# A change to a kernel

A Trainium2 kernel in raw Bass. Each change is traced through the code before it is run; then its result is given, and at the end why.

## The inputs

The reference program's inputs, by name, type and shape:

~~~text
L0_attn_hidden_states: float32 [2, 1024, 256]
L0_attn_Wx: float32 [128, 256]
L0_attn_bx: float32 [128]
L0_attn_Wz: float32 [512, 256]
L0_attn_bz: float32 [512]
L0_attn_conv_w: float32 [512, 1, 4]
L0_attn_conv_b: float32 [512]
L0_attn_WB: float32 [128, 256]
L0_attn_WC: float32 [512, 256]
L0_attn_Wdt_down: float32 [128, 256]
L0_attn_Wdt: float32 [512, 128]
L0_attn_bdt: float32 [512]
L0_attn_A_log: float32 [512, 16]
L0_attn_D: float32 [512]
L0_attn_Wout: float32 [256, 512]
L0_attn_bout: float32 [256]
L0_ffn_gate_kernel: float32 [256, 8]
L0_ffn_w0_kernel: float32 [8, 256, 512]
L0_ffn_w1_kernel: float32 [8, 256, 512]
L0_ffn_wo_kernel: float32 [8, 512, 256]
L0_c: float32 [2, 256]
L0_wmod: float32 [256, 1536]
~~~

## The kernel

This version passes the check below. Parts that the changes do not touch are left out, as marked.

~~~python
import itertools
from contextlib import ExitStack
import numpy as np
import concourse.bass as bass
from concourse import mybir
F32 = mybir.dt.float32
BF16 = mybir.dt.bfloat16
U32 = mybir.dt.uint32
I32 = mybir.dt.int32
ALU = mybir.AluOpType
ACT = mybir.ActivationFunctionType
AX = mybir.AxisListType
P = 128
NB = 2
L = 1024
# ... lines 16 to 20 left out
NE = 8
MLP = 512
T = NB * L
NT = T // P
# ... lines 25 to 27 left out
HF = 512
# ... lines 29 to 41 left out
NS = (2 * T - NE) // P + NE
EPS = 1e-5
XW = DM + 5
BX, CB, BDT, DD, BZ, CW, AL = 0, CH, 2 * CH, 3 * CH, 4 * CH, 5 * CH, 5 * CH + CH * DC
NCOL = AL + DIN // BLK
CI8, CIS, CYW, CTRI = P, P + NE, P + NE + NS, P + NE + NS + 2 * P - BLK
SPAIRS = (NS - 3) // 2
RT = T + P
# ... lines 50 to 55 stand in the diff
    with ctx:
        def sb(name, shape, dt=F32):
            return ctx.enter_context(nc.sbuf_tensor(name, shape, dt))
        def sem(name):
            return ctx.enter_context(nc.semaphore(name))
        xs_dram = nc.dram_tensor("expert_in_scratch", (XR, XW), F32, kind="Internal").ap()
# ... lines 62 to 66 left out
        PS = ctx.enter_context(nc.psum_tensor("PS", [P, 8, HF], F32))
        x_tok = sb("x_tok", [P, NT, DM])
        hT = sb("hT", [P, KD, T])
        uT = sb("uT", [P, NB * CH, L])
        col = sb("col", [P, NCOL])
        bdt2 = sb("bdt2", [P, CH])
        bx_rows = sb("bx_rows", [P, 1])
        acol = sb("acol", [P, CH, DS])
        negA = sb("negA", [P, NB, CH * DS])
        state_rows = sb("state_rows", [P, HB * DS])
        ident = sb("ident", [P, P])
        iota8 = sb("iota8", [P, NE])
# ... lines 79 to 85 stand in the diff
        grow = sb("grow", [P, NB, 4, DM])
        gate_sb = sb("gate_sb", [P, KD, NE])
        wz_sb = sb("wz_sb", [P, KD, DIN])
        wout_sb = sb("wout_sb", [P, CH, DM])
        wout0 = sb("wout0", [P, CH, DM])
        w12 = sb("w12", [P, 4, NT])
        posu = sb("posu", [P, 2, NT], U32)
        etab = sb("etab", [P, NS], I32)
        rtab = sb("rtab", [P, NS], I32)
        ef = sb("ef", [P, NS])
        wsel = sb("wsel", [P, NS])
        wtab = sb("wtab", [P, NS])
        btab = sb("btab", [P, NS])
        ptab = sb("ptab", [P, NS], U32)
        nhalf = sb("nhalf", [P, NT])
        spread = sb("spread", [P, L])
        stat = sb("stat", [P, NT, 6])
        mv = sb("mv", [P, NT, 2])
        rstd = sb("rstd", [P, NT])
        Y = sb("Y", [P, NB * CH * L])
        POOL = 2 * NE * KD * MLP + NT * XW
        pool = sb("pool", [P, POOL])
        def carve(area, size):
            at = [0]
            def take(n, dt=F32):
                words = n if dt is not BF16 else n // 2
                a = area[:, at[0]:at[0] + words]
                at[0] += words
                assert at[0] <= size, at[0]
                return a if dt is F32 else a.bitcast(dt)
            return take
        take = carve(Y, NB * CH * L)
# ... lines 118 to 131 left out
        take = carve(pool, POOL)
# ... lines 133 to 149 left out
        take = carve(pool, POOL)
# ... lines 151 to 158 left out
        take = carve(pool, POOL)
        w0_sb = take(NE * KD * MLP).rearrange("p (e k n) -> p e k n", e=NE, k=KD)
        w1_sb = take(NE * KD * MLP).rearrange("p (e k n) -> p e k n", e=NE, k=KD)
        h2row = take(NT * XW).rearrange("p (t n) -> p t n", t=NT)
        take = carve(hT[:, :, :].rearrange("p k n -> p (k n)"), KD * T)
        x2n = take(TQ * DM).rearrange("p (r n) -> p r n", r=TQ)
        h2s = take(2 * KD * P).rearrange("p (r k n) -> p r k n", r=2, k=KD)
        top8 = take(NT * 8).rearrange("p (t n) -> p t n", t=NT)
        i8 = take(NT * 8, U32).rearrange("p (t n) -> p t n", t=NT)
        idx2 = take(NT * 2).rearrange("p (q i t) -> p q i t", q=NQ, i=2)
        lgt = take(NT * NE).rearrange("p (t n) -> p t n", t=NT)
        oh = take(2 * NT * NE).rearrange("p (q i t n) -> p q i t n", q=NQ, i=2, t=TQ)
        ohp = take(2 * NT * NE).rearrange("p (q i t n) -> p q i t n", q=NQ, i=2, t=TQ)
        ohs = take(NT * NE, BF16).rearrange("p (t n) -> p t n", t=NT)
        sums = take(NQ * NE, BF16).rearrange("p (q n) -> p q n", q=NQ)
        gsum = take(NQ * NE).rearrange("p (q n) -> p q n", q=NQ)
        tri = take(P, BF16)
        ones = take(P, BF16)
        onef = take(NE)
        e_rows = take(NE)
        place = take(NT * NE).rearrange("p (t n) -> p t n", t=NT)
        posf = take(2 * NT).rearrange("p (q i t) -> p q i t", q=NQ, i=2)
        cnt = take(NE)
# ... lines 182 to 189 stand in the diff
        xgT = take(2 * KD * P).rearrange("p (r k n) -> p r k n", r=2, k=KD)
        sil = take(2 * MLP).rearrange("p (r n) -> p r n", r=2)
        inter = take(2 * MLP).rearrange("p (r n) -> p r n", r=2)
        intT = take(2 * MLP).rearrange("p (r k n) -> p r k n", r=2, k=KM)
        yo = take(2 * DM).rearrange("p (r n) -> p r n", r=2)
        gsel = take(2 * DM).rearrange("p (r n) -> p r n", r=2)
        x_in, small_in, w_in, sels_in = [sem(f"x_in{q}") for q in range(4)], sem("small_in"), sem("w_in"), sem("sels_in")
        cT_in, ident_in, wmod_col_in, wmod_row_in, wa_in, wC_in = (sem(n) for n in ("cT_in", "ident_in", "wmod_col_in", "wmod_row_in", "wa_in", "wC_in"))
        silu_c, mod_mm, mod_step, rows_out, grow_in = (sem(n) for n in ("silu_c", "mod_mm", "mod_step", "rows_out", "grow_in"))
        col_done, zero_done, nhalf_done = sem("col_done"), sem("zero_done"), sem("nhalf_done")
        acol_mm, acol_turned, acol_out, acol_in = (sem(n) for n in ("acol_mm", "acol_turned", "acol_out", "acol_in"))
        stat_done, aggr_done, rstd_done = sem("stat_done"), sem("aggr_done"), sem("rstd_done")
        xn_done, turned, h_done = sem("xn_done"), sem("turned"), sem("h_done")
        six_mm, six_copied, x_mm, dt_mm, C_mm, C_copied = (sem(n) for n in ("six_mm", "six_copied", "x_mm", "dt_mm", "C_mm", "C_copied"))
        bx_in, heads_done, conv_by_done, w_conv_mm, w_conv_done = (
            sem(n) for n in ("bx_in", "heads_done", "conv_by_done", "w_conv_mm", "w_conv_done"))
        xpad_done, u_done, conv_mm, taps_in = sem("xpad_done"), sem("u_done"), sem("conv_mm"), [sem("taps_in0"), sem("taps_in1")]
        sp_abs, sp_exp, sp_w, sp_ln, sp_k, sp_sub, sp_min = (
            sem(n) for n in ("sp_abs", "sp_exp", "sp_w", "sp_ln", "sp_k", "sp_sub", "sp_min"))
        dt_free, delta_done, du_made = sem("dt_free"), sem("delta_done"), sem("du_made")
        du_out, du_in = [sem("du_out0"), sem("du_out1")], [sem("du_in0"), sem("du_in1")]
        B_hi, B_rest, B_mid, B_lo = (sem(n) for n in ("B_hi", "B_rest", "B_mid", "B_lo"))
        B_out, C_out = sem("B_out"), [sem("C_out0"), sem("C_out1")]
        c_over, passed = sem("c_over"), sem("passed")
        sel_done, stk_free = sem("sel_done"), sem("stk_free")
        stk_in, crep_in = [sem("stk_in0"), sem("stk_in1")], [sem(f"crep_in{h}") for h in range(RC)]
        brep_mm, exp_done, dbu_done, ud_done = sem("brep_mm"), sem("exp_done"), sem("dbu_done"), sem("ud_done")
        spread_in, shared_done = sem("spread_in"), sem("shared_done")
        scan_done, prod_done, ysum_done, yev_done = sem("scan_done"), sem("prod_done"), sem("ysum_done"), sem("yev_done")
        d_done, zero_rows, xs_zeroed, z_mm, sz_done = (sem(n) for n in ("d_done", "zero_rows", "xs_zeroed", "z_mm", "sz_done"))
        folded, gated, bout_done = (sem(n) for n in ("folded", "gated", "bout_done"))
        regated = sem("regated")
        o_mm, x2_step, stat2_done, aggr2_done, rstd2_done, centred = (
            sem(n) for n in ("o_mm", "x2_step", "stat2_done", "aggr2_done", "rstd2_done", "centred"))
# ... lines 224 to 236 stand in the diff
            return k - shared_to(k)
        def shared_to(k):
            return sum(j < k for j in SHARED)
        def pair(bank):
            return PS[:, bank:bank + 2, :].rearrange("p a n -> p (a n)")
# ... lines 242 to 245 left out
        def _(sp):
# ... lines 247 to 269 left out
            for r in range(2):
                sp.sem_inc(C_out[r], 16)
                sp.sem_inc(taps_in[r], 16)
            sp.sem_inc(B_out, 16 * CH)
# ... lines 274 to 278 left out
            sp.dma_start(grow[:, :, :, :].rearrange("p b i n -> p (b i n)"),
                         rows_dram.rearrange("b n -> (b n)").unsqueeze(0).broadcast_to([P, NB * 4 * DM])).then_inc(grow_in, 16)
# ... lines 281 to 308 left out
            for landed, n in [(B_out, CH * (1 + NB) - 1)] + [(o, NB * CH // 2) for o in C_out]:
                sp.wait_ge(landed, 16 * (1 + n))
            sp.sem_inc(stk_free, 1)
            sp.wait_ge(zero_rows, 4)
            sp.dma_start(xs_dram[NE * RT:XR, :].rearrange("(n p) c -> p n c", p=P),
                         zrow[:, :].unsqueeze(1).broadcast_to([P, 8, XW])).then_inc(xs_zeroed, 16)
            sp.sem_inc(prod_done, RC)
            def B_of(g2, r):
                sp.dma_start(stk[0:PARTS * 32, r, :],
                             B_dram[bass.ds(g2 * 2 + r, 1)].rearrange("g a i n -> (g a i) n")).then_inc(stk_in[r], 16)
            def du_of(g2, r):
                sp.dma_start(du[:, r, :], du_dram[bass.ds(g2 * 2 + r, 1)].rearrange("g p n -> (g p) n")).then_inc(du_in[r], 16)
            def w0_of(e):
                sp.wait_ge(exp_done, DS * (e + 1))
                sp.dma_start(w0_sb[:, e], w0[e].rearrange("(k p) n -> p k n", p=P)).then_inc(w01_in, 16)
            def C_of(g2, last):
                for r in range(2):
                    for k in range(DS):
                        sp.wait_ge(prod_done, g2 * (2 * DS) + (r * DS + k + 1))
                        sp.dma_start(crep[:, k % RC, :],
                                     C_dram.rearrange("(h s) n -> h s n", s=DS)[bass.ds((g2 * 2 + r) * HC, HC), k, :]
                                     .unsqueeze(0).broadcast_to([DS, HC, L])).then_inc(crep_in[k % RC], 16)
# ... lines 331 to 344 left out
            with sp.Fori(0, NG // 2 - 1) as g2:
# ... lines 346 to 350 left out
            for e in range(NE):
                sp.dma_start(w1_sb[:, e], w1[e].rearrange("(k p) n -> p k n", p=P)).then_inc(w01_in, 16)
            sp.wait_ge(gated, NG)
            for e in range(NE):
                sp.dma_start(wo_sb[:, e], wo[e].rearrange("(k p) n -> p k n", p=P)).then_inc(wo_in, 16)
            for q in range(NQ):
# ... lines 357 to 376 stand in the diff
                    sp.sem_inc(passed, 1)
                    sp.wait_ge(meta_done, s2 * 8 + 4 * (r + 1))
                    rows_in(first, r)
            sp.wait_ge(xT_mm, NS - 2)
            sp.wait_ge(meta_done, 4 * (NS - 2))
            rows_in(row_of(NS - 1), 0)
        @block.tensor
        def _(pe):
            pe.wait_ge(wmod_col_in, 16)
            pe.wait_ge(silu_c, 1)
            for j in range(2 * KD):
                for k in range(KD):
                    m = pe.matmul(PS[:, 0, NB * j:NB * j + NB], wmod_sb[:, k, P * j:P * j + P], sc[:, k, :],
# ... lines 390 to 393 left out
            pe.transpose(PS[0:DIN // BLK, 1, 0:P], col[:, AL:NCOL], ident[:, :]).then_inc(acol_mm, 1)
            pe.wait_ge(conv_by_done, 1)
            for c in range(CH):
                m = pe.transpose(PS[:, 2, P * c:P * c + P], conv_by[:, c, :], ident[:, :])
# ... lines 398 to 400 left out
            for half in range(2):
                for k in range(KD):
                    m = pe.matmul(PS[0:NB, 3 - 2 * half, :], sc[:, k, :], wmod_sb[:, k, HF * (half + 1):HF * (half + 2)],
# ... lines 404 to 417 left out
            pe.sem_inc(C_copied, 1)
            pe.sem_inc(dt_free, 1)
            pe.sem_inc(u_done, 2)
            pe.sem_inc(conv_mm, 2)
# ... lines 422 to 478 left out
            pe.sem_inc(sz_done, 2)
# ... lines 480 to 487 left out
            pe.sem_inc(dbu_done, 1)
            pe.sem_inc(yev_done, 1)
            def front(g2, r, k):
# ... lines 491 to 501 left out
                if k == DS - 1:
                    pe.wait_ge(brep_mm, n)
                    pe.sem_inc(stk_free, 1)
# ... lines 505 to 517 left out
            def outward_y(t):
# ... lines 519 to 526 left out
                if t >= 4:
                    pe.wait_ge(x2_step, t - 3)
# ... lines 529 to 531 left out
                m.then_inc(o_mm, 1)
# ... lines 533 to 547 left out
            with pe.Fori(0, NG // 2 - 1) as g2:
                blocks_of(g2, False)
            blocks_of(NG // 2 - 1, True)
            def turn_h2(t):
# ... lines 552 to 554 left out
                for k in range(KD):
                    m = pe.transpose(PS[:, 4 + t % 2, P * k:P * k + P], h2row[:, t, P * k:P * k + P], ident[:, :])
                m.then_inc(h2_mm, 1)
            def logits(t):
                q, i = t // TQ, t % TQ
                pe.wait_ge(h2_done, t + 1)
                if q >= 2 and i == 0:
                    pe.wait_ge(rank_read, q - 1)
                for k in range(KD):
                    m = pe.matmul(PS[:, 6 + q % 2, NE * i:NE * i + NE], h2s[:, t % 2, k, :], gate_sb[:, k, :],
                                  start=k == 0, stop=k == KD - 1)
# ... lines 566 to 572 stand in the diff
                        parts.append((ones, sums[:, q, :]))
                    if i < TQ:
                        parts.append((tri, ohs[:, TQ * q + i, :]))
                    for n, (w, rhs) in enumerate(parts):
                        m = pe.matmul(to, w, rhs, start=n == 0, stop=n == len(parts) - 1)
                m.then_inc(rank_mm, 1)
            for t in range(TQ - 1, 2 * TQ):
                outward_y(t)
            for q in range(NQ):
                first = TQ * q
                turn_h2(first)
                for t in range(first + 1, first + TQ):
                    turn_h2(t)
                    logits(t - 1)
                logits(first + TQ - 1)
                if q < NQ - 2:
                    outward_y(first + 2 * TQ)
                ranks(q)
# ... lines 591 to 597 stand in the diff
                for k in range(KD):
                    m = pe.transpose(PS[:, 0, P * k:P * k + P], xg[:, r, P * k:P * k + P], ident[:, :])
# ... lines 600 to 607 stand in the diff
                    for k in range(KD):
                        m = pe.matmul(PS[:, bank, :], xgT[:, r, k, :],
                                      w[:, bass.ds(e, 1), k, :].rearrange("p e n -> p (e n)"), start=k == 0, stop=k == KD - 1)
                    m.then_inc(ready, 1)
            def turn_inter(s2, r):
                pe.wait_ge(inter_done, s2 * 2 + (r + 3))
                pe.wait_ge(iT_done, s2 * 2 + (r + 1))
                for k in range(KM):
                    m = pe.transpose(PS[:, 1, P * k:P * k + P], inter[:, r, P * k:P * k + P], ident[:, :])
                m.then_inc(iT_mm, 1)
            def outward(s2, r):
                e = expert_of(s2, r)
                pe.wait_ge(iT_done, s2 * 2 + (r + 2))
                pe.wait_ge(yo_done, s2 * 2 + (r + 1))
                for k in range(KM):
# ... lines 623 to 629 stand in the diff
            pe.sem_inc(inter_done, 2)
            pe.sem_inc(iT_done, 1)
# ... lines 632 to 638 stand in the diff
                    turn_inter(s2, r)
                    hidden(s2 + r, 1 - r)
                    outward(s2, r)
            turn(SPAIRS + 1, 0)
            turn_inter(SPAIRS, 0)
            hidden(SPAIRS, 1)
            outward(SPAIRS, 0)
            turn_inter(SPAIRS, 1)
            hidden(SPAIRS + 1, 0)
            outward(SPAIRS, 1)
            turn_inter(SPAIRS + 1, 0)
            outward(SPAIRS + 1, 0)
        @block.scalar
        def _(act):
# ... lines 653 to 663 left out
            act.dma_start(iota8[:, :], consts[:, CI8:CI8 + NE]).then_inc(small_in, 16)
            act.dma_start(iota_s[:, :], consts[:, CIS:CIS + NS]).then_inc(small_in, 16)
# ... lines 666 to 670 left out
            act.activation(w_conv, PS[:, 2, :].rearrange("p (c m) -> p c m", c=CH), ACT.Copy).then_inc(w_conv_done, 1)
# ... lines 672 to 735 left out
            def spread_rows():
                act.wait_ge(sels_in, 16)
                for j in range(HB):
                    act.activation(sel[0:PARTS * 32].rearrange("p s (b j q) -> p j s b q", j=HB, b=DS)[:, j],
                                   state_rows[0:PARTS * 32, DS * j:DS * j + DS].unsqueeze(2).unsqueeze(3)
                                   .broadcast_to([PARTS * 32, DS, DS, HC // HB]), ACT.Copy).then_inc(sel_done, 1)
# ... lines 742 to 753 left out
            act.sem_inc(scan_done, 2)
            decay = negA[:, :, :].rearrange("p b n -> p (b n)")
            def decays(g2, r, k):
                n = r * DS + k
                act.wait_ge(scan_done, g2 * (2 * DS) + (n + 1))
                act.activation(pair(2 * (k % 2)).unsqueeze(1),
                               delta[:, bass.ds(g2 * 2 + r, 1), :], ACT.Exp,
                               scale=decay[:, bass.ds(g2 * (2 * DS) + n, 1)]).then_inc(exp_done, 1)
# ... lines 762 to 764 left out
            def leave(g2, r):
                act.wait_ge(ysum_done, g2 * (2 * DS) + ((r + 1) * DS + RC))
                act.sem_inc(passed, 1)
                act.activation(uT[:, bass.ds(g2 * 2 + r, 1), :], pair(6).unsqueeze(1),
                               ACT.Copy).then_inc(yev_done, 1)
            def skip(g2, r):
                chunk = uT[:, bass.ds(g2 * 2 + r, 1), :]
                act.activation(chunk, chunk, ACT.Copy, scale=Dcol[:, bass.ds(g2 * 2 + r, 1)]).then_inc(ud_done, 1)
            def decays_of(g2, first):
                for r in range(2):
                    for k in range(DS):
# ... lines 776 to 780 left out
                        if k == LAG - 1 and not (first and r == 0):
                            leave(g2 - (1 - r), 1 - r)
            decays_of(0, True)
            with act.Fori(1, NG // 2) as g2:
                decays_of(g2, False)
            leave(NG // 2 - 1, 1)
            def take_h2(t):
# ... lines 788 to 790 left out
                act.activation(h2s[:, t % 2], PS[:, 4 + t % 2, 0:DM].rearrange("p (k n) -> p k n", k=KD), ACT.Copy).then_inc(h2_done, 1)
            def gap_exp(q):
                tiles = slice(TQ * q, TQ * q + TQ)
                act.wait_ge(gap_done, q + 1)
                act.activation(w12[:, 1, tiles], w12[:, 0, tiles], ACT.Exp).then_inc(ex_done, 1)
            for q in range(NQ):
# ... lines 797 to 803 stand in the diff
                act.activation(xgT[:, r], PS[:, 0, 0:DM].rearrange("p (k n) -> p k n", k=KD),
                               ACT.Copy).then_inc(xT_done, 1)
            def silu_h(s2, r):
# ... lines 807 to 813 stand in the diff
            silu_h(0, 0)
            with act.Fori(0, SPAIRS) as s2:
                for r in range(2):
                    take_rows(s2 + 1, r)
                    silu_h(s2 + r, 1 - r)
            take_rows(SPAIRS + 1, 0)
            silu_h(SPAIRS, 1)
            silu_h(SPAIRS + 1, 0)
        @block.vector
        def _(dve):
            dve.wait_ge(ident_by_in, 16)
            dve.tensor_reduce(heads, ident_by.rearrange("p (h i s) -> p h s i", h=HB, s=DS), AX.X, ALU.add).then_inc(heads_done, 1)
# ... lines 826 to 833 left out
            def normal_x(b):
                dve.wait_ge(rstd_done, b * 2 + 2)
                for j in range(2):
                    if b:
                        dve.wait_ge(turned, (b - 1) * 2 + (j + 1))
                    for t in range(4):
                        at = b * NTB + (4 * j + t)
                        dve.tensor_scalar(xn[:, j, t, :], x_tok[:, at, :], mv[:, at, 0:1],
                                          rstd[:, at:at + 1], ALU.subtract, ALU.mult).then_inc(xn_done, 1)
# ... lines 843 to 845 left out
            dve.tensor_tensor(conv_by.rearrange("p c (k r) -> p (c k) r", k=DC),
                              heads.rearrange("p h s -> p (h s)").unsqueeze(1).broadcast_to([P, CH * DC, HB * DS]),
                              col[:, CW:CW + CH * DC].unsqueeze(2).broadcast_to([P, CH * DC, HB * DS]), ALU.mult).then_inc(conv_by_done, 1)
# ... lines 849 to 851 left out
            dve.tensor_copy(aturn.rearrange("n (k s) -> n k s", k=BLK),
                            PS[0:DIN // BLK, 1, 0:P].rearrange("n (s k) -> n k s", k=BLK)).then_inc(acol_turned, 1)
            dve.wait_ge(mod_mm, 1)
            dve.tensor_copy(modc[:, :, :], PS[:, 0, 0:2 * KD * NB].rearrange("p (j b) -> p j b", b=NB)).then_inc(mod_step, 1)
            dve.wait_ge(mod_step, 1)
            dve.tensor_scalar(modc[:, KD:2 * KD, :], modc[:, KD:2 * KD, :], 1.0, None, ALU.add).then_inc(mod_step, 1)
# ... lines 858 to 862 left out
            dve.tensor_copy(mod_rows[:, 3, :], PS[0:NB, 3, DM:2 * DM]).then_inc(mod_step, 1)
            dve.tensor_copy(mod_rows[:, 0, :], PS[0:NB, 3, 0:DM]).then_inc(mod_step, 1)
            dve.tensor_copy(mod_rows[:, 1, :], PS[0:NB, 1, DM:2 * DM]).then_inc(mod_step, 1)
            dve.tensor_scalar(mod_rows[:, 2, :], PS[0:NB, 1, 0:DM], 1.0, None, ALU.add).then_inc(mod_step, 1)
# ... lines 867 to 869 left out
            dve.tensor_scalar(gate_tmp[:, 0], gates, 0.0, 2.0, ALU.is_ge, ALU.mult).then_inc(mod_step, 1)
            dve.scalar_tensor_tensor(gate_tmp[:, 1], gates, -1.0, gates, ALU.mult, ALU.max).then_inc(mod_step, 1)
# ... lines 872 to 874 left out
            dve.scalar_tensor_tensor(gates, gate_tmp[:, 0], -1.0, gate_tmp[:, 1], ALU.add, ALU.mult).then_inc(mod_step, 1)
            dve.memset(zrow[:, :], 0.0).then_inc(zero_rows, 1)
            dve.wait_ge(small_in, 16 * 3)
            dve.tensor_reduce(since[:, :], tri_f[:, :], AX.X, ALU.add).then_inc(zero_rows, 1)
            dve.wait_ge(zero_rows, 2)
            dve.tensor_scalar(zrow[:, DM:DM + 1], since[:, :], float(1 - P), None, ALU.add).then_inc(zero_rows, 1)
            dve.wait_ge(zero_rows, 3)
            dve.tensor_scalar(since[:, :], since[:, :], float(T + 1 - P), None, ALU.add).then_inc(zero_rows, 1)
# ... lines 883 to 885 left out
            dve.tensor_scalar(negA[:, :, :], negA[:, :, :], -1.0, None, ALU.mult).then_inc(col_done, 1)
            dve.memset(x_pad[:, 0:DC - 1], 0.0).then_inc(zero_done, 1)
            dve.tensor_scalar(bdt2[:, :], col[:, BDT:BDT + CH], 2.0, None, ALU.mult).then_inc(zero_done, 1)
            dve.wait_ge(placed_w, 2)
            dve.sem_inc(sp_min, 2)
            with dve.Fori(0, NB) as b:
                def one_plus(c):
                    dve.wait_ge(sp_exp, b * CH + (c + 1))
                    dve.tensor_scalar(spw[:, c % 2, :], spa[:, c % 2, :], 1.0, None, ALU.add).then_inc(sp_w, 1)
                def rounding(c):
                    dve.wait_ge(sp_ln, b * CH + (c + 1))
                    dve.scalar_tensor_tensor(spw[:, c % 2, :], spw[:, c % 2, :], -1.0, spa[:, c % 2, :],
                                             ALU.add, ALU.subtract).then_inc(sp_k, 1)
                def delta_of(c):
                    dve.wait_ge(sp_k, b * CH + (c + 1))
                    dve.tensor_tensor(spl[:, c % 2, :], spl[:, c % 2, :], spw[:, c % 2, :], ALU.subtract).then_inc(sp_sub, 1)
# ... lines 902 to 906 left out
                    dve.tensor_tensor(chunk, spl[:, c % 2:c % 2 + 1, :], chunk, ALU.add).then_inc(delta_done, 1)
# ... lines 908 to 916 left out
                dve.tensor_tensor(B_st, B_st, B_parts[:, 0, :], ALU.subtract).then_inc(B_rest, 1)
                one_plus(1)
                dve.wait_ge(B_mid, b + 1)
                dve.tensor_tensor(B_parts[:, 2, :], B_st, B_parts[:, 1, :], ALU.subtract).then_inc(B_lo, 1)
# ... lines 921 to 937 left out
            dve.tensor_tensor(wout0[:, :, :], wout_sb[:, :, :], ga[0].broadcast_to([P, CH, DM]), ALU.mult).then_inc(folded, 1)
            dve.wait_ge(folded, 1)
            dve.tensor_tensor(wout_sb[:, :, :], wout_sb[:, :, :], ga[1].broadcast_to([P, CH, DM]), ALU.mult).then_inc(folded, 1)
            dve.wait_ge(folded, 2)
            for b in range(NB):
                mine = x_tok[:, NTB * b:NTB * b + NTB, :]
                dve.tensor_tensor(grow[:, b, 0, :], grow[:, b, 0, :], row, ALU.mult).then_inc(bout_done, 1)
                dve.wait_ge(bout_done, 2 * b + 1)
                dve.tensor_tensor(mine, mine, ga[b].broadcast_to([P, NTB, DM]), ALU.add).then_inc(bout_done, 1)
            def drive(g2, r, k):
# ... lines 948 to 952 left out
                dve.tensor_tensor(dbu[:, owned_to(k) % 2, :], pair(4), du[:, r, :], ALU.mult).then_inc(dbu_done, 1)
            def scan(g2, r, k):
# ... lines 955 to 963 left out
                dve.tensor_tensor_scan(hst[:, k % HR, :], pair(2 * (k % 2)), driven, 0.0,
                                       ALU.mult, ALU.add).then_inc(scan_done, 1)
# ... lines 966 to 975 left out
            with dve.Fori(0, NG // 2 - 1) as g2:
# ... lines 977 to 979 left out
            def step(ins):
                ins.then_inc(route_step, 1)
                route[0] += 1
            def settled():
                dve.wait_ge(route_step, route[0])
            def route_tables():
                dve.wait_ge(ysum_done, RC + NG * DS)
                step(dve.tensor_copy(tri, tri_f[:, :]))
# ... lines 988 to 993 stand in the diff
            def measured(t):
                dve.wait_ge(x2_step, t + 1)
                dve.bn_stats(stat[:, t, :], x_tok[:, t, :]).then_inc(stat2_done, 1)
            def gathered(t):
                dve.wait_ge(stat2_done, t + 1)
                dve.bn_aggr(mv[:, t, :], stat[:, t, :]).then_inc(aggr2_done, 1)
            def centre(t):
# ... lines 1001 to 1003 left out
                dve.scalar_tensor_tensor(x2n[:, t % TQ, :], x_tok[:, t, :], mv[:, t, 0:1], grow[:, t // NTB, 2, :],
                                         ALU.subtract, ALU.mult).then_inc(centred, 1)
            def h2_of(t):
                dve.wait_ge(centred, t + 1)
                dve.wait_ge(rstd2_done, 2 * (t // TQ) + 2)
                dve.scalar_tensor_tensor(h2row[:, t, 0:DM], x2n[:, t % TQ, :], rstd[:, t:t + 1], grow[:, t // NTB, 3, :],
                                         ALU.mult, ALU.add).then_inc(h2_rows, 1)
            def pick(q):
                tiles = slice(TQ * q, TQ * q + TQ)
                dve.wait_ge(g_mm, TQ * q + TQ)
                step(dve.tensor_copy(lgt[:, tiles, :].rearrange("p t n -> p (t n)"), PS[:, 6 + q % 2, 0:TQ * NE]))
                settled()
# ... lines 1016 to 1020 left out
                dve.tensor_tensor(w12[:, 0, tiles], top8[:, tiles, 1], top8[:, tiles, 0], ALU.subtract).then_inc(gap_done, 1)
                dve.wait_ge(index_done, TQ * q + TQ)
                step(dve.tensor_copy(idx2[:, q].rearrange("p i t -> p t i"), i8[:, tiles, 0:2]))
                settled()
                step(dve.tensor_tensor(oh[:, q], iota8[:, :].unsqueeze(1).unsqueeze(1).broadcast_to([P, 2, TQ, NE]),
                                       idx2[:, q].unsqueeze(3).broadcast_to([P, 2, TQ, NE]), ALU.is_equal))
                settled()
                step(dve.tensor_tensor(ohs[:, tiles, :], oh[:, q, 0], oh[:, q, 1], ALU.add))
                settled()
                dve.sem_inc(picked, 1)
                if q < NQ - 1:
                    step(dve.tensor_reduce(gsum[:, q, :], ohs[:, tiles, :].rearrange("p t n -> p n t"), AX.X, ALU.add))
                    settled()
                    if q:
                        step(dve.tensor_tensor(sums[:, q + 1, :], sums[:, q, :], gsum[:, q, :], ALU.add))
                    else:
                        step(dve.tensor_copy(sums[:, q + 1, :], gsum[:, q, :]))
            def weights(q):
                tiles = slice(TQ * q, TQ * q + TQ)
                dve.wait_ge(ex_done, q + 1)
                step(dve.tensor_scalar(w12[:, 2, tiles], w12[:, 1, tiles], 1.0, None, ALU.add))
                step(dve.tensor_copy(h2row[:, tiles, DM + 2], idx2[:, q, 0, :]))
                settled()
                step(dve.reciprocal(w12[:, 2, tiles], w12[:, 2, tiles]))
                settled()
                step(dve.tensor_tensor(h2row[:, tiles, DM + 4], w12[:, 1, tiles], w12[:, 2, tiles], ALU.mult))
                settled()
                step(dve.tensor_tensor(h2row[:, tiles, DM + 3], w12[:, 2, tiles], h2row[:, tiles, DM + 4], ALU.subtract))
            def place_of(q):
                tiles = slice(TQ * q, TQ * q + TQ)
                dve.wait_ge(rank_mm, q + 1)
                step(dve.tensor_tensor(place[:, tiles, :], PS[:, 6 + q % 2, P:P + TQ * NE].rearrange("p (t n) -> p t n", n=NE),
                                       e_rows.unsqueeze(1).broadcast_to([P, TQ, NE]), ALU.add))
                settled()
                dve.sem_inc(rank_read, 1)
                step(dve.tensor_tensor(ohp[:, q], oh[:, q], place[:, tiles, :].unsqueeze(1).broadcast_to([P, 2, TQ, NE]), ALU.mult))
                settled()
                step(dve.tensor_reduce(posf[:, q], ohp[:, q], AX.X, ALU.add))
                settled()
# ... lines 1060 to 1065 stand in the diff
            def residual(q):
                first = TQ * q
                added_y(first)
                for t in range(first + 1, first + TQ):
                    added_y(t)
                    measured(t - 1)
                measured(first + TQ - 1)
                for t in range(first, first + TQ):
# ... lines 1074 to 1083 left out
            for q in range(NQ):
                if q < NQ - 1:
                    residual(q + 1)
                pick(q)
                weights(q)
                place_of(q)
                if q < NQ - 1:
# ... lines 1091 to 1098 stand in the diff
            settled()
            step(dve.tensor_copy(cnt, cnti))
            settled()
# ... lines 1102 to 1120 stand in the diff
                dve.wait_ge(h01_mm, s2 * 2 + (r + 3))
                dve.wait_ge(iT_mm, s2 * 2 + (r + 1))
                dve.tensor_tensor(inter[:, r, :], sil[:, r, :], PS[:, 3 + 2 * r, :], ALU.mult).then_inc(inter_done, 1)
            def take_inter(s2, r):
                dve.wait_ge(iT_mm, s2 * 2 + (r + 3))
                dve.wait_ge(oe_mm, s2 * 2 + (r + 1))
                dve.tensor_copy(intT[:, r].rearrange("p k n -> p (k n)"), PS[:, 1, :]).then_inc(iT_done, 1)
            def noted_of(s2, r):
                slot = bass.ds(s2 * 2 + r, 1)
                dve.wait_ge(xg_in[r], s2 * 16 + 16)
                dve.tensor_scalar(wsel[:, slot], xg[:, r, DM + 2:DM + 3], ef[:, slot], xg[:, r, DM + 3:DM + 4],
                                  ALU.is_equal, ALU.mult).then_inc(meta_done, 1)
                dve.tensor_copy(btab[:, slot], xg[:, r, DM + 1:DM + 2]).then_inc(meta_done, 1)
                dve.tensor_scalar(ptab[:, slot], xg[:, r, DM:DM + 1], -1.0, float(T), ALU.mult, ALU.add).then_inc(meta_done, 1)
                dve.wait_ge(meta_done, s2 * 8 + (4 * r + 1))
                dve.tensor_tensor(wtab[:, slot], wsel[:, slot], xg[:, r, DM + 4:DM + 5], ALU.add).then_inc(meta_done, 1)
            def leave(s2, r):
                slot = bass.ds(s2 * 2 + r, 1)
                dve.wait_ge(meta_done, s2 * 8 + 4 * (r + 1))
                dve.wait_ge(yo_done, s2 * 2 + (r + 1))
                dve.scalar_tensor_tensor(gsel[:, r, :], grow[:, 1, 1, :], btab[:, slot], grow[:, 0, 1, :],
                                         ALU.mult, ALU.add).then_inc(gsel_done, 1)
                dve.wait_ge(gsel_done, s2 * 2 + (r + 1))
                dve.wait_ge(oe_mm, s2 * 2 + (r + 3))
                dve.wait_ge(yo_free, s2 * 2 + (r + 1))
# ... lines 1146 to 1152 stand in the diff
            noted_of(0, 0)
            noted_of(0, 1)
            gate_h(0, 0)
            with dve.Fori(0, SPAIRS) as s2:
                for r in range(2):
# ... lines 1158 to 1161 left out
            take_inter(SPAIRS, 0)
            noted_of(SPAIRS + 1, 0)
            gate_h(SPAIRS, 1)
            leave(SPAIRS, 0)
            take_inter(SPAIRS, 1)
            gate_h(SPAIRS + 1, 0)
            leave(SPAIRS, 1)
            take_inter(SPAIRS + 1, 0)
            leave(SPAIRS + 1, 0)
        @block.gpsimd
        def _(gp):
            gp.memset(nhalf[:, :], -0.5).then_inc(nhalf_done, 1)
            gp.wait_ge(nhalf_done, 1)
            for b in range(NB):
                half = slice(NTB * b, NTB * b + NTB)
                gp.wait_ge(aggr_done, NTB * b + NTB)
                gp.tensor_scalar(rstd[:, half], mv[:, half, 1], EPS, None, ALU.add).then_inc(rstd_done, 1)
                gp.wait_ge(rstd_done, 2 * b + 1)
                gp.tensor_tensor(rstd[:, half], rstd[:, half], nhalf[:, half], ALU.pow).then_inc(rstd_done, 1)
            for g in range(NG):
# ... lines 1182 to 1187 left out
                gp.tensor_tensor(du_st[g % 2], delta[:, g, :], uT[:, g, :], ALU.mult).then_inc(du_made, 1)
            def weigh(g2, r, k):
# ... lines 1190 to 1193 left out
                gp.tensor_tensor(prod[:, k % PR, :], hst[:, k % HR, :], crep[:, k % RC, :], ALU.mult).then_inc(prod_done, 1)
            def gate_y(g2, r):
                chunk = bass.ds(g2 * 2 + r, 1)
                gp.wait_ge(yev_done, g2 * 2 + (r + 2))
                gp.sem_inc(passed, 1)
                gp.tensor_tensor(uT[:, chunk, :], uT[:, chunk, :], szT[:, chunk, :], ALU.mult).then_inc(gated, 1)
            def weighed_of(g2, first):
                for r in range(2):
                    for k in range(DS):
# ... lines 1203 to 1205 left out
                        if k == RC + 2 and not (first and r == 0):
                            gate_y(g2 - (1 - r), 1 - r)
            def share(g2, r, k):
                gp.wait_ge(du_in[r], g2 * 16 + 16)
                gp.wait_ge(spread_in, g2 * (2 * len(SHARED)) + (r * len(SHARED) + shared_to(k) + 1))
                gp.tensor_tensor(spread[:, :], spread[:, :], du[:, r, :], ALU.mult).then_inc(shared_done, 1)
            gp.sem_inc(ysum_done, RC)
            weighed_of(0, True)
            with gp.Fori(1, NG // 2) as g2:
                weighed_of(g2, False)
            gp.wait_ge(ysum_done, RC + NG * DS)
            gp.memset(h2row[:, 0:NTB, DM + 1], 0.0)
            gp.memset(h2row[:, NTB:NT, DM + 1], 1.0).then_inc(noted, 1)
            gp.tensor_scalar(h2row[:, :, DM], iota_s[:, 0:NT], float(-P), since[:, :], ALU.mult, ALU.add).then_inc(noted, 1)
            def rstd_of(q):
                tiles = slice(TQ * q, TQ * q + TQ)
                gp.wait_ge(aggr2_done, TQ * q + TQ)
                gp.tensor_scalar(rstd[:, tiles], mv[:, tiles, 1], EPS, None, ALU.add).then_inc(rstd2_done, 1)
                gp.wait_ge(rstd2_done, 2 * q + 1)
                gp.tensor_tensor(rstd[:, tiles], rstd[:, tiles], nhalf[:, tiles], ALU.pow).then_inc(rstd2_done, 1)
# ... lines 1226 to 1232 stand in the diff
            for q in range(NQ):
                gp.wait_ge(placed, q + 1)
                if q < NQ - 2:
                    send(q, slice(0, 3))
                    rstd_of(q + 2)
# ... lines 1238 to 1243 stand in the diff
                gp.wait_ge(yo_done, 2 + slot + 1)
                if slot:
                    gp.wait_ge(added, 16 * slot)
                    gp.sem_inc(yo_free, 1)
                gp.indirect_dma_start(out=out, out_offset=bass.IndirectOffsetOnAxis(ap=ptab[:, slot:slot + 1], axis=0),
                                      in_=yo[:, slot % 2, :], in_offset=None, bounds_check=T - 1, oob_is_err=False,
                                      compute_op=ALU.add).then_inc(added, 16)
            gp.wait_ge(added, 16 * NS)
def kernel(**inputs):
# ... lines 1253 to 1261 left out
    def repeated(v):
        v = v.reshape(DXB // DS, 1, DS, -1)
        return _np.broadcast_to(v, (DXB // DS, DIN // DXB, DS, v.shape[-1])).reshape(DIN, -1)
    cols = _np.concatenate([by_channel(repeated(at["bx"])), by_channel(at["conv_b"]), by_channel(at["bdt"]),
                            by_channel(at["D"]), by_channel(at["bz"]), by_channel(at["conv_w"].reshape(DIN, DC)),
                            at["A_log"].reshape(DIN // BLK, BLK, DS).transpose(2, 1, 0).reshape(P, -1)], axis=1)
    rows = _np.broadcast_to(at["bout"][None], (P, DM))
# ... lines 1269 to 1271 left out
    consts[:, CIS:CIS + NS] = _np.arange(NS)
# ... lines 1273 to 1295 left out
~~~

## The check

Each version is built for the chip and then run in the instruction-level simulator with its race detector on. The run must end, and the outputs must be finite and agree with the reference within bounds. A version can fail by a data race, a semaphore race, a deadlock, NaN or inf, wrong values, a read of memory that it has not written, or a refusal by the build. The simulator fills memory that was never written with NaN and refuses most reads of bytes that still belong to an earlier tile. The race detector takes semaphore waits and drains, with what follows from them, as order. Queue order serves between TensorE's matmuls and transposes, except in the row-tile case below; on another engine it does not order a compute instruction's write after an earlier compute instruction's read, whatever the distance. It also counts as data races, when nothing orders them, two engines on one PSUM bank and 32-partition quadrant, reads included; two matmuls from different row tiles of one tiling mode into one bank and quadrant; and two Pool instructions in which different Q7 cores both read or both write the same 16 partitions, the cores being counted from each operand's start partition. A wait on an engine's compute instruction covers its earlier compute instructions. Most reads of SBUF or PSUM bytes last written under another tensor's name are refused, padding included.

## Change 1, to the kernel above

~~~diff
--- before.py
+++ after.py
@@ -50,6 +50,7 @@
 XR = NE * RT + 8 * P
 NQ = 4
 TQ = NT // NQ
+NX = NS - NE
 assert NS % 2 and NS - T * 2 // P <= 8
 def adaln_mamba_moe(nc, x, cols, rows, consts, sels, cT, wmod, wx, wz, wB, wC, wdd, wdt, wout, gate, w0, w1, wo, out):
     ctx = ExitStack()
@@ -79,7 +80,8 @@
         iota_s = sb("iota_s", [P, NS])
         tri_f = sb("tri_f", [P, P])
         zrow = sb("zrow", [P, XW])
-        tail_row = sb("tail_row", [P, NE], I32)
+        tail_row = sb("tail_row", [P, NE], U32)
+        ready = sb("ready", [P, NE], I32)
         since = sb("since", [P, 1])
         Dcol = sb("Dcol", [P, NB * CH])
         modc = sb("modc", [P, 2 * KD, NB])
@@ -182,8 +184,10 @@
         cnti = take(NE, I32)
         off = take(NE)
         fall = take(NE)
-        reach = take(NE * NS).rearrange("p (j s) -> p j s", s=NS)
-        rf = take(NS)
+        reach = take(NE * NX).rearrange("p (j s) -> p j s", s=NX)
+        rf = take(NX)
+        own_row = take(NE)
+        late = take(NE)
         wo_sb = Y[:, :].rearrange("p (e k n) -> p e k n", e=NE, k=KM)
         take = carve(uT[:, :, :].rearrange("p c n -> p (c n)"), NB * CH * L)
         xg = take(2 * XW).rearrange("p (r n) -> p r n", r=2)
@@ -224,13 +228,13 @@
         h2_rows, h2_mm, h2_done, g_mm = (sem(n) for n in ("h2_rows", "h2_mm", "h2_done", "g_mm"))
         route_step, gap_done, ex_done, max_done, index_done, picked, rank_mm, rank_read, count_mm = (
             sem(n) for n in ("route_step", "gap_done", "ex_done", "max_done", "index_done", "picked", "rank_mm", "rank_read", "count_mm"))
-        w01_in, wo_in, sent, xg_in = sem("w01_in"), sem("wo_in"), sem("sent"), [sem("xg_in0"), sem("xg_in1")]
+        w01_in, wo_in, sent, xg_in = sem("w01_in"), sem("wo_in"), [sem(f"sent{q}") for q in range(NQ)], [sem("xg_in0"), sem("xg_in1")]
         xT_mm, xT_done, h0_mm, h01_mm, sil_done, inter_done = (sem(n) for n in ("xT_mm", "xT_done", "h0_mm", "h01_mm", "sil_done", "inter_done"))
         iT_mm, iT_done, oe_mm, yo_done = (sem(n) for n in ("iT_mm", "iT_done", "oe_mm", "yo_done"))
         x2_out, noted, meta_done, gsel_done, yo_free, added = (sem(n) for n in ("x2_out", "noted", "meta_done", "gsel_done", "yo_free", "added"))
         col_in = sem("col_in")
         ident_by_in, wdt_in, wz_in, placed_w = (sem(n) for n in ("ident_by_in", "wdt_in", "wz_in", "placed_w"))
-        placed, tails_known = sem("placed"), sem("tails_known")
+        placed, tails_known, ready_known = sem("placed"), sem("tails_known"), sem("ready_known")
         def by_place(rows):
             return rows.rearrange("(h b) n -> b h n", h=HC)
         def owned_to(k):
@@ -357,20 +361,25 @@
                 tiles = slice(TQ * q, TQ * q + TQ)
                 sp.wait_ge(x2_step, TQ * q + TQ)
                 sp.dma_start(out_dram[:, tiles, :], x_tok[:, tiles, :]).then_inc(x2_out, 16)
-            sp.wait_ge(tails_known, 1)
+            def rows_in(first, r):
+                sp.dma_start(xg[:, r, :], xs_dram[bass.ds(first, P), :]).then_inc(xg_in[r], 16)
+            sp.wait_ge(o_mm, NT)
+            sp.wait_ge(ready_known, 1)
+            for q in range(NQ - 1):
+                sp.wait_ge(sent[q], 16 * 2 * TQ)
             for e in range(NE):
-                first = sp.value_load(tail_row[0:1, e:e + 1], min_val=0, max_val=XR - P)
-                sp.dma_start(xs_dram[bass.ds(first, P), :], zrow[:, :]).then_inc(xs_zeroed, 16)
-            sp.wait_ge(c_over, 3)
-            sp.wait_ge(xs_zeroed, 16 * (NE + 1))
-            sp.wait_ge(sent, 16 * 2 * NT)
+                if e >= 2:
+                    sp.wait_ge(xT_mm, e - 1)
+                    sp.wait_ge(meta_done, 4 * (e - 1))
+                landed = sp.value_load(ready[0:1, e:e + 1], min_val=1, max_val=16 * (2 * TQ + NE))
+                sp.wait_ge(sent[NQ - 1], landed)
+                rows_in(e * RT, e % 2)
+            sp.wait_ge(c_over, 1)
+            sp.wait_ge(xs_zeroed, 16)
+            sp.wait_ge(sent[NQ - 1], 16 * (2 * TQ + NE))
             def row_of(slot):
                 return sp.value_load(rtab[0:1, bass.ds(slot, 1)], min_val=0, max_val=XR - P)
-            def rows_in(first, r):
-                sp.dma_start(xg[:, r, :], xs_dram[bass.ds(first, P), :]).then_inc(xg_in[r], 16)
-            rows_in(row_of(0), 0)
-            rows_in(row_of(1), 1)
-            with sp.Fori(0, SPAIRS) as s2:
+            with sp.Fori(NE // 2 - 1, SPAIRS) as s2:
                 for r in range(2):
                     first = row_of(s2 * 2 + (r + 2))
                     sp.wait_ge(xT_mm, s2 * 2 + (r + 1))
@@ -566,7 +575,7 @@
                 m.then_inc(g_mm, 1)
             def ranks(q):
                 pe.wait_ge(picked, q + 1)
-                for i in range(TQ + (q == NQ - 1)):
+                for i in range(TQ + (q >= NQ - 2)):
                     to = PS[:, 6 + q % 2, P + NE * i:P + NE * i + NE]
                     parts = [(ones, ohs[:, TQ * q + j, :]) for j in range(i)]
                     if q:
@@ -591,7 +600,6 @@
                 if q < NQ - 2:
                     for t in range(first + 2 * TQ + 1, first + 3 * TQ):
                         outward_y(t)
-            pe.drain().then_inc(c_over, 1)
             def turn(s2, r):
                 pe.wait_ge(xg_in[r], s2 * 16 + 16)
                 pe.wait_ge(xT_done, s2 * 2 + (r + 1))
@@ -600,8 +608,9 @@
                 m.then_inc(xT_mm, 1)
             def expert_of(s2, r):
                 return pe.value_load(etab[0:1, bass.ds(s2 * 2 + r, 1)], min_val=0, max_val=NE - 1)
-            def hidden(s2, r):
-                e = expert_of(s2, r)
+            def hidden(s2, r, e=None):
+                if e is None:
+                    e = expert_of(s2, r)
                 pe.wait_ge(xT_done, s2 * 2 + (r + 2))
                 pe.wait_ge(inter_done, s2 * 2 + (r + 1))
                 for bank, w, ready in ((2 + 2 * r, w0_sb, h0_mm), (3 + 2 * r, w1_sb, h01_mm)):
@@ -623,7 +632,7 @@
                     m = pe.matmul(PS[:, 6 + r, 0:DM], intT[:, r, k, :],
                                   wo_sb[:, bass.ds(e, 1), k, :].rearrange("p e n -> p (e n)"), start=k == 0, stop=k == KM - 1)
                 m.then_inc(oe_mm, 1)
-            pe.wait_ge(c_over, 3)
+            pe.wait_ge(x2_step, NT)
             pe.wait_ge(w01_in, 16 * 2 * NE)
             pe.wait_ge(wo_in, 16 * NE)
             pe.sem_inc(xT_done, 1)
@@ -632,7 +641,8 @@
             pe.sem_inc(yo_done, 2)
             turn(0, 0)
             turn(0, 1)
-            hidden(0, 0)
+            hidden(0, 0, 0)
+            pe.wait_ge(c_over, 1)
             with pe.Fori(0, SPAIRS) as s2:
                 for r in range(2):
                     turn(s2 + 1, r)
@@ -797,7 +807,6 @@
                 for t in range(TQ * q, TQ * q + TQ):
                     take_h2(t)
                 gap_exp(q)
-            act.drain().then_inc(c_over, 1)
             def take_rows(s2, r):
                 act.wait_ge(xT_mm, s2 * 2 + (r + 1))
                 act.wait_ge(h01_mm, s2 * 2 + (r + 1))
@@ -807,7 +816,6 @@
                 act.wait_ge(h0_mm, s2 * 2 + (r + 1))
                 act.wait_ge(inter_done, s2 * 2 + (r + 1))
                 act.activation(sil[:, r, :], PS[:, 2 + 2 * r, :], ACT.Silu).then_inc(sil_done, 1)
-            act.wait_ge(c_over, 3)
             act.sem_inc(h01_mm, 2)
             take_rows(0, 0)
             take_rows(0, 1)
@@ -988,6 +996,10 @@
                 step(dve.memset(ones, 1.0))
                 step(dve.memset(onef, 1.0))
                 step(dve.tensor_scalar(e_rows, iota8[:, :], float(RT), None, ALU.mult))
+                step(dve.tensor_copy(ef[:, 0:NE], iota8[:, :]))
+                step(dve.tensor_copy(etab[:, 0:NE], iota8[:, :]))
+                settled()
+                step(dve.tensor_scalar(own_row, e_rows, since[:, :], float(T), ALU.subtract, ALU.add))
             def added_y(t):
                 dve.wait_ge(o_mm, t + 1)
                 dve.tensor_tensor(x_tok[:, t, :], PS[:, t % 4, 0:DM], x_tok[:, t, :], ALU.add).then_inc(x2_step, 1)
@@ -1060,6 +1072,11 @@
                 step(dve.tensor_copy(posu[:, :, tiles], posf[:, q]))
                 settled()
                 dve.sem_inc(placed, 1)
+                if q == NQ - 2:
+                    step(dve.tensor_scalar(late, PS[:, 6 + q % 2, P + TQ * NE:P + TQ * NE + NE], float(P),
+                                           float(16 * (2 * TQ + NE) - 1), ALU.is_lt, ALU.mult))
+                    settled()
+                    dve.tensor_scalar(ready[:, :], late, 1.0, None, ALU.add).then_inc(ready_known, 1)
             def gate_y(c):
                 dve.wait_ge(yev_done, 1 + c + 1)
                 dve.tensor_tensor(uT[:, c, :], uT[:, c, :], szT[:, c, :], ALU.mult).then_inc(gated, 1)
@@ -1091,8 +1108,8 @@
                     normal_h2(q + 1)
             step(dve.tensor_copy(cnt, PS[:, 6 + (NQ - 1) % 2, P + TQ * NE:P + TQ * NE + NE]))
             settled()
-            dve.tensor_tensor(tail_row[:, :], cnt, e_rows, ALU.add).then_inc(tails_known, 1)
-            step(dve.tensor_scalar(cnti, cnt, float(P - 1), None, ALU.add))
+            dve.tensor_tensor(tail_row[:, :], cnt, own_row, ALU.add).then_inc(tails_known, 1)
+            step(dve.tensor_scalar(cnti, cnt, -1.0, 0.0, ALU.add, ALU.max))
             dve.wait_ge(tails_known, 1)
             settled()
             step(dve.tensor_scalar(cnti, cnti, 7, None, ALU.arith_shift_right))
@@ -1102,19 +1119,19 @@
             step(dve.tensor_tensor_scan(off, onef, cnt, 0.0, ALU.mult, ALU.add))
             step(dve.tensor_scalar(fall, cnt, float(-P), float(RT), ALU.mult, ALU.add))
             settled()
-            step(dve.tensor_tensor(reach, iota_s[:, :].unsqueeze(1).broadcast_to([P, NE, NS]),
-                                   off.unsqueeze(2).broadcast_to([P, NE, NS]), ALU.is_ge))
+            step(dve.tensor_tensor(reach, iota_s[:, 0:NX].unsqueeze(1).broadcast_to([P, NE, NX]),
+                                   off.unsqueeze(2).broadcast_to([P, NE, NX]), ALU.is_ge))
             settled()
-            step(dve.tensor_reduce(ef[:, :], reach.rearrange("p j s -> p s j"), AX.X, ALU.add))
+            step(dve.tensor_reduce(ef[:, NE:NS], reach.rearrange("p j s -> p s j"), AX.X, ALU.add))
             settled()
-            step(dve.tensor_scalar(etab[:, :], ef[:, :], float(NE - 1), None, ALU.min))
-            step(dve.tensor_tensor(reach, reach, fall.unsqueeze(2).broadcast_to([P, NE, NS]), ALU.mult))
+            step(dve.tensor_scalar(etab[:, NE:NS], ef[:, NE:NS], float(NE - 1), None, ALU.min))
+            step(dve.tensor_tensor(reach, reach, fall.unsqueeze(2).broadcast_to([P, NE, NX]), ALU.mult))
             settled()
             step(dve.tensor_reduce(rf, reach.rearrange("p j s -> p s j"), AX.X, ALU.add))
             settled()
-            step(dve.scalar_tensor_tensor(rf, iota_s[:, :], float(P), rf, ALU.mult, ALU.add))
+            step(dve.scalar_tensor_tensor(rf, iota_s[:, 1:NX + 1], float(P), rf, ALU.mult, ALU.add))
             settled()
-            step(dve.tensor_copy(rtab[:, :], rf))
+            step(dve.tensor_copy(rtab[:, NE:NS], rf))
             dve.drain().then_inc(c_over, 1)
             def gate_h(s2, r):
                 dve.wait_ge(sil_done, s2 * 2 + (r + 1))
@@ -1146,7 +1163,7 @@
                 dve.scalar_tensor_tensor(yo[:, r, :], PS[:, 6 + r, 0:DM], wtab[:, slot], gsel[:, r, :],
                                          ALU.mult, ALU.mult).then_inc(yo_done, 1)
             dve.tensor_tensor(grow[:, 1, 1, :], grow[:, 1, 1, :], grow[:, 0, 1, :], ALU.subtract).then_inc(regated, 1)
-            dve.wait_ge(c_over, 3)
+            dve.wait_ge(c_over, 1)
             dve.wait_ge(regated, 1)
             dve.sem_inc(iT_mm, 2)
             dve.sem_inc(oe_mm, 2)
@@ -1226,7 +1243,7 @@
             def send(q, part):
                 for t, i in list(itertools.product(range(TQ * q, TQ * q + TQ), range(2)))[part]:
                     gp.indirect_dma_start(out=xs_dram, out_offset=bass.IndirectOffsetOnAxis(ap=posu[:, i, t:t + 1], axis=0),
-                                          in_=h2row[:, t, :], in_offset=None).then_inc(sent, 16)
+                                          in_=h2row[:, t, :], in_offset=None).then_inc(sent[q], 16)
             rstd_of(0)
             rstd_of(1)
             gp.wait_ge(noted, 2)
@@ -1238,6 +1255,10 @@
                     send(q, slice(3, 2 * TQ))
                 else:
                     send(q, slice(0, 2 * TQ))
+            gp.wait_ge(tails_known, 1)
+            for e in range(NE):
+                gp.indirect_dma_start(out=xs_dram, out_offset=bass.IndirectOffsetOnAxis(ap=tail_row[:, e:e + 1], axis=0),
+                                      in_=zrow[:, :], in_offset=None).then_inc(sent[NQ - 1], 16)
             gp.wait_ge(x2_out, 16 * 4)
             gp.sem_inc(yo_free, 2)
             for slot in range(NS):
~~~

### Trace

1. Hunks in order.
- NX = NS − NE = 39 − 8 = 31 (T = 2048, NT = 16, TQ = 4, XR = 8·2176 + 1024).
- `tail_row` becomes U32; `ready` (I32) is new.
- `reach` and `rf` shrink to NX; `own_row` and `late` are carved in hT.
- `sent` becomes four semaphores; `ready_known` is new.
- SP: the tail writes go; eight fixed first-block loads `rows_in(e * RT, e % 2)` appear, each behind a register-valued wait on `sent[NQ - 1]`; the loop starts at 3.
- PE: `ranks(2)` gets a count column; the drain goes; `hidden(0, 0, 0)` runs before `c_over`.
- ACT: drain and `c_over` wait go.
- DVE: `own_row`, early `etab`/`ef`, `late`, `ready`, and tables for slots 8..38.
- GP: sends count on `sent[q]`; eight tail scatters count on `sent[3]`.

2. Space and names. The hT carve loses 8·8 + 8 = 72 words and gains 16, so it shrinks. `ready` adds 32 bytes per partition. The loop variable `ready` inside `hidden` is local to that function, so it does not replace the tensor that SP reads. The reuse of `landed` on SP follows a finished loop.

3. Tail rows. With tri_f strictly upper triangular, its row sum is 127 − p, so `since` is T − p. The printed uses agree: h2row column DM becomes T − token, and `ptab` recovers the token. Then `own_row` = e·RT − (T − p) + T = e·RT + p, and `tail_row` = e·RT + cnt + p. One index per partition, 128 distinct rows; the largest is cnt + 127 ≤ 2175 inside the expert's 2176 rows. e_rows is settled before `own_row` reads it, and later `settled()` calls cover `own_row`. GP reads the indices after `tails_known`. This closes.

4. Table arithmetic. `cnti` = max(cnt − 1, 0) >> 7 is the number of blocks beyond the first. Extra slot s of expert e starts at P(s + 1) + Σ(RT − P·n_j) over finished experts, which is e·RT + P(1 + s − Σn_j). That matches `iota_s[:, 1:NX + 1]`. The extra blocks are at most (4096 − 8)/128 = 31 = NX. Unused slots have ef = 8 and row 8·RT + P(s + 1 − total). The total is at least 32 − 8 = 24, so the largest is 8·RT + 7P = XR − P, within the bound and within the zeroed rows. This closes.

5. The count column. For q = 2, i = TQ adds ones·ohs over the four tiles and ones·sums[2], giving counts over three quarters, at columns 160..167 of bank 6. DVE reads them after `rank_mm` ≥ 3. PE next uses bank 7 for q = 3; bank 6 is next written by `outward(0, 0)`, after PE's `c_over` wait, which covers the DVE read. `late` is 255 where the count is below 128, and `ready` is then 256, otherwise 1. The maximum allowed, 16·(8 + 8) = 256, agrees.

6. Does early PE work collide in PSUM? `turn` writes bank 0 and `hidden(0, 0, 0)` banks 2 and 3. DVE's `added_y` reads of banks 0 to 3 are covered by `x2_step` ≥ NT. Banks 4 and 5, read by ACT's `take_h2`, are covered by `h2_done` waits in `logits`. Bank 1 is written after `c_over`. No conflict here.

7. Does xg overwrite uT that is still in use? SP waits `o_mm` ≥ NT, which ends PE's last `outward_y`. ACT's xgT follows xT_mm, which follows xg_in. ACT's early `sem_inc(h01_mm, 2)` precedes `take_rows`, whose xT_done gates PE's `hidden`, so those increments remain ordered. This closes.

8. SP pipeline. e = 0, 1 issue directly; e = 2 waits xT_mm ≥ 1 and meta_done ≥ 4; e = 7 waits 6 and 24. The loop at s2 = 3 begins at slot 8; s2 = 17, r = 1 gives slot 37; the last line gives 38. DVE reaches `noted_of` after its own `c_over`, which needs nothing from these loads. In the late case GP's tails need only `tails_known`. No cycle.

9. Data on xs_dram. For count ≥ 128 after three quarters, rows e·RT..+127 were written by quarters 0 to 2, each awaited at its full 16·8 = 128. Quarter 3 and the tails write ranks at or above that count, so their rows are disjoint from the early read. For count < 128 the wait is for all 256. The bytes are sound on both branches, provided the detector uses real rows. The old code's SP tail writes beside unawaited GP sends show that row-level disjointness was already relied on.

10. Can the value 1 be met by different increments? GP issues eight sends of quarter 3, `send(q, slice(0, 2 * TQ))`, with `then_inc(sent[q], 16)` and no wait between them. Eight tail scatters then add to the same semaphore behind `tails_known`, with no wait on earlier completions. SP runs `sp.wait_ge(sent[NQ - 1], landed)` with landed = 1 whenever the three-quarter count is ≥ 128. Some 3072 assignments over 8 experts average 384, so 1 is the ordinary value.

11. The Trainium skill's DMA page says that nothing orders DMAs across the 16 engines, that only the full count means landed, and that DMAs in flight on one semaphore can fill each other's count. So `sent[3] >= 1` may be met by send 0, or by a part of send 1 through 7, and even by a tail scatter's engine. No line makes one of them the sole source. The first three quarters are awaited at a full total, where every increment is needed; 256 is likewise a total. Only 1 is a partial value. That the data needs nothing from this wait does not make the wait well determined: the check lists a wait that different increments can meet as a fault in itself.

12. Does an earlier wait cover it? The waits on `sent[0..2]` are on other semaphores, and `ready_known` comes from DVE before `placed` for quarter 3 can exist. Therefore SP can reach the wait with `sent[3]` at 0 and all eight sends still to come. The suspicion stays open to the failure.

13. Weighing. Addresses, tables, banks and the pipeline close. The remaining fault is the partial wait at 1 on a semaphore shared by unordered DMAs, met at e = 0 for any well-filled expert. Its doubt is whether the detector takes increments of one Pool queue as ordered. The forecast is a semaphore race on `sent[NQ - 1]`.

Verdict before the run: it fails with a semaphore race (chance of passing: 36 in 100).

### Result

The version failed with a semaphore race.

~~~text
SemaphoreRace: SP (I-612) waits for semaphore $221 sent3 >= 1, which can be met by Pool (I-5066) (incremented it to 16) and also by Pool (I-5109) (incremented it to 240): on hardware the wait may pass after either.
~~~

## Trying a fix

Steps 10 to 12 found this: SP (I-612) waits for sent3 >= 1, a partial value; Pool's I-5066 (to 16) or I-5109 (to 240) can meet it. One repair is to give the ordinary value one sole source, ordered ahead of every send of quarter 3; a DVE seed before `ready` supplies it.

~~~diff
--- before.py
+++ after.py
@@ -372,10 +372,10 @@
                     sp.wait_ge(xT_mm, e - 1)
                     sp.wait_ge(meta_done, 4 * (e - 1))
-                landed = sp.value_load(ready[0:1, e:e + 1], min_val=1, max_val=16 * (2 * TQ + NE))
+                landed = sp.value_load(ready[0:1, e:e + 1], min_val=16, max_val=16 * (2 * TQ + NE + 1))
                 sp.wait_ge(sent[NQ - 1], landed)
                 rows_in(e * RT, e % 2)
             sp.wait_ge(c_over, 1)
             sp.wait_ge(xs_zeroed, 16)
-            sp.wait_ge(sent[NQ - 1], 16 * (2 * TQ + NE))
+            sp.wait_ge(sent[NQ - 1], 16 * (2 * TQ + NE + 1))
             def row_of(slot):
                 return sp.value_load(rtab[0:1, bass.ds(slot, 1)], min_val=0, max_val=XR - P)
@@ -1075,7 +1075,8 @@
                 if q == NQ - 2:
                     step(dve.tensor_scalar(late, PS[:, 6 + q % 2, P + TQ * NE:P + TQ * NE + NE], float(P),
-                                           float(16 * (2 * TQ + NE) - 1), ALU.is_lt, ALU.mult))
+                                           float(16 * (2 * TQ + NE)), ALU.is_lt, ALU.mult))
                     settled()
-                    dve.tensor_scalar(ready[:, :], late, 1.0, None, ALU.add).then_inc(ready_known, 1)
+                    dve.sem_inc(sent[NQ - 1], 16)
+                    dve.tensor_scalar(ready[:, :], late, 16.0, None, ALU.add).then_inc(ready_known, 1)
             def gate_y(c):
                 dve.wait_ge(yev_done, 1 + c + 1)
~~~

The seed precedes both `ready_known`, which SP awaits, and the fourth `placed`, which Pool awaits before its quarter 3 sends. The value 16 is therefore met by the seed alone, and later increments are ordered after it. A late expert waits for all 272, as does the final wait. The remaining risk is a hidden race between the early block reads and the unordered scatters into `xs_dram`, which relies on the detector using real rows. Chance of passing: 77 in 100.

The patched version stopped with an error in the simulator.

~~~text
RuntimeError: Attempt to update semaphore #221 sent3 in software dma but it must start at 0 and instead its value is 16
~~~

### A second try, on top of the first

The run shows that the diagnosis was not refuted but the patch fell short: DVE's seed left semaphore #221 sent3 at 16, and a software DMA, here the first Pool send of quarter 3, demands a start at 0. The seeds on `C_out` and `taps_in` that SP adds are no model for Pool's indirect DMAs. So `sent[NQ - 1]` must carry DMA increments alone and be awaited only at its total, 16 * (2 * TQ + NE) = 256. The choice moves to `ready_known`. DVE raises it to 1. Pool, after `tails_known` and its own wait for 256, raises it to 2. SP waits there for 1 or 2, by `ready`. Pool's increment follows DVE's through `tails_known`, so each value has one source.

~~~diff
--- before.py
+++ after.py
@@ -372,10 +372,10 @@
                     sp.wait_ge(xT_mm, e - 1)
                     sp.wait_ge(meta_done, 4 * (e - 1))
-                landed = sp.value_load(ready[0:1, e:e + 1], min_val=16, max_val=16 * (2 * TQ + NE + 1))
-                sp.wait_ge(sent[NQ - 1], landed)
+                landed = sp.value_load(ready[0:1, e:e + 1], min_val=1, max_val=2)
+                sp.wait_ge(ready_known, landed)
                 rows_in(e * RT, e % 2)
             sp.wait_ge(c_over, 1)
             sp.wait_ge(xs_zeroed, 16)
-            sp.wait_ge(sent[NQ - 1], 16 * (2 * TQ + NE + 1))
+            sp.wait_ge(sent[NQ - 1], 16 * (2 * TQ + NE))
             def row_of(slot):
                 return sp.value_load(rtab[0:1, bass.ds(slot, 1)], min_val=0, max_val=XR - P)
@@ -1075,8 +1075,7 @@
                 if q == NQ - 2:
                     step(dve.tensor_scalar(late, PS[:, 6 + q % 2, P + TQ * NE:P + TQ * NE + NE], float(P),
-                                           float(16 * (2 * TQ + NE)), ALU.is_lt, ALU.mult))
+                                           1.0, ALU.is_lt, ALU.mult))
                     settled()
-                    dve.sem_inc(sent[NQ - 1], 16)
-                    dve.tensor_scalar(ready[:, :], late, 16.0, None, ALU.add).then_inc(ready_known, 1)
+                    dve.tensor_scalar(ready[:, :], late, 1.0, None, ALU.add).then_inc(ready_known, 1)
             def gate_y(c):
                 dve.wait_ge(yev_done, 1 + c + 1)
@@ -1261,4 +1260,6 @@
                 gp.indirect_dma_start(out=xs_dram, out_offset=bass.IndirectOffsetOnAxis(ap=tail_row[:, e:e + 1], axis=0),
                                       in_=zrow[:, :], in_offset=None).then_inc(sent[NQ - 1], 16)
+            gp.wait_ge(sent[NQ - 1], 16 * (2 * TQ + NE))
+            gp.sem_inc(ready_known, 1)
             gp.wait_ge(x2_out, 16 * 4)
             gp.sem_inc(yo_free, 2)
~~~

The software DMAs again start `sent[NQ - 1]` at 0, and both waits on it ask for the total of 256. `ready_known` reaches 1 only by DVE and 2 only by Pool afterwards. Pool's new wait needs nothing from the early loads, so no cycle arises. No semaphore or memory is added. A race between early reads and later scatters, hidden so far, is the main risk left. Chance of passing: 82 in 100.

The patched version passed the check.

The pass bears the cause out: with sent3 awaited only at its full total, and 1 or 2 awaited on `ready_known`, the race is gone. It does not show that this is the only repair. It does not test each hunk alone, and the patched version was not run on a chip. The patch cures the fault and keeps the early loads. It gives up some overlap: Pool's accumulating DMAs, among others, now follow all of quarter 3's sends and tails. No other printed wait needs the same repair.

## Why change 1 failed

The rule that decides is the one that the message spells out for a semaphore race: a wait must not be one that different unordered increments can meet. The Trainium skill's DMA page supports it: nothing orders DMAs across the 16 engines, and only the full count means landed. Before the change SP awaited one semaphore for all sends at its total, `16 * 2 * NT`, so every increment was needed.

On a chip the early wait would be harmless: where 1 is used, the first block lies in rows that quarters 0 to 2 filled, and those are awaited at 128 each. It only delays SP until a part of some send lands (not run).

The trace in hindsight. Steps 10 and 11 decided it, and their findings hold; step 9 had already found the data sound. Only the end of step 11 credits the check with too much: the check names semaphore races without defining them, and the definition comes from the message. In step 4 the bound (4096 - 8)/128 takes all eight experts as used; with k used experts it is (4096 - k)/128, and since k is at least 2 it still rounds down to 31. Recounted: 16·(2·4 + 8) = 256; 16·8 = 128 per earlier quarter; 39 − 8 = 31; 240/16 = 15, so the second increment named is the fifteenth, likely a tail scatter. The result settles the doubt of step 13: the checker does not take increments from one Pool queue as ordered. Step 3 took the meaning of `tri_f` from its uses, since its filling is left out. Step 9 left open whether the detector uses real rows, and the pass of the patched version supports that. The first try's seed broke a separate demand, that a software DMA's semaphore starts at 0.

To carry over. For each value that a wait can ask for, one from a register included, check which increments can meet it. Where several unordered DMAs may be in flight on the semaphore, a value above what has surely arrived but below the total with all of theirs can be met by different ones, even a value meant as "no need to wait". An increment that the wait does not count is safe when it is ordered after the wait or after the increments that the wait counts. One cure is to put such a choice on a semaphore whose increments are ordered; a seed ahead of the first software DMA on its semaphore is refused.
